# A change to a kernel

A Trainium2 kernel in raw Bass. Each change is traced through the code before it is run; then its result is given, and at the end why.

## The inputs

From the reference program:

~~~python
kernel_name = 'mk_recurrent_d2_jaxref_r8_7c6531'
~~~

The reference program's inputs, by name, type and shape:

~~~text
L0_attn_qkv: float32 [1, 2048, 128]
L0_attn_Wq: float32 [128, 128]
L0_attn_bq: float32 [128]
L0_attn_Wk: float32 [128, 32]
L0_attn_bk: float32 [32]
L0_attn_Wv: float32 [128, 32]
L0_attn_bv: float32 [32]
L0_attn_Wo: float32 [128, 128]
L0_attn_bo: float32 [128]
L0_attn_slopes: float32 [16]
L0_ffn_norm_weight: float32 [128]
L0_ffn_router_weight: float32 [16, 128]
L0_ffn_router_bias: float32 [16]
L0_ffn_fc1_weight: float32 [16, 512, 128]
L0_ffn_fc1_bias: float32 [16, 512]
L0_ffn_fc2_weight: float32 [16, 128, 512]
L0_ffn_fc2_bias: float32 [16, 128]
L1_attn_W_rvk: float32 [384, 128]
L1_attn_W_out: float32 [128, 128]
L1_attn_time_decay: float32 [128]
L1_attn_time_first: float32 [128]
L1_ffn_gate_w: float32 [128, 8]
L1_ffn_gate_b: float32 [8]
L1_ffn_w1: float32 [8, 128, 512]
L1_ffn_b1: float32 [8, 512]
L1_ffn_w2: float32 [8, 512, 128]
L1_ffn_b2: float32 [8, 128]
L1_ffn_ws1: float32 [128, 512]
L1_ffn_bs1: float32 [512]
L1_ffn_ws2: float32 [512, 128]
L1_ffn_bs2: float32 [128]
~~~

## The kernel

This version passes the check below. Parts that the changes do not touch are left out, as marked.

~~~python
import concourse.bass as bass
import numpy as np
from concourse import mybir
from contextlib import ExitStack
F32, BF16, U32 = mybir.dt.float32, mybir.dt.bfloat16, mybir.dt.uint32
ALU, ACT, AX = mybir.AluOpType, mybir.ActivationFunctionType, mybir.AxisListType
T, D, P = 2048, 128, 128
TT = T // P
QC = 512
NCH = T // QC
TPC = QC // P
EPS = 1e-5
H, KVH, DH = 16, 4, 8
G = H // KVH
SCALE = float(DH) ** -0.5
BLK = 32
BIAS_ROWS = 8
KROWS = 3 * BLK
HIDDEN = -1e30
E0, F0 = 16, 512
CAP = T // E0
FT = F0 // P
# ... lines 23 to 28 stand in the diff
TOPK_FROM, TOPK_EVERY, TOKENS_TAKE, QUADS_PER_STEP = 20, 2, 9, 0.9
NEG_BIG = -1e38
# ... lines 31 to 58 left out
        for _ in range(min(n, n_max - done)):
# ... lines 60 to 85 left out
        for at, step in list(late):
# ... lines 87 to 104 left out
MAX_BANKS = (0, 1, 7)
SIDE = ("v", "route", "turn_max", "turn_out", "routeT", "token_of", "fc1", "take", "hidden", "fc2", "y", "wT", "attnT", "s0", "xn1")
def two_layers(nc, x_d, Wq_d, bq_d, Wk_d, bk_d, Wv_d, bv_d, Wo_d, bo_d, slopes_d, nw_d, rw_d, rb_d, fc1_d, fc1b_d,
# ... lines 108 to 114 left out
    with ExitStack() as ctx:
        def sb(name, shape, dt=F32):
            return ctx.enter_context(nc.sbuf_tensor(name, shape, dt))
        def sem(name):
            return ctx.enter_context(nc.semaphore(name))
        def scratch(name, shape, dt=F32):
            return nc.dram_tensor(name, shape, dt, kind="Internal").ap()
        bank = [ctx.enter_context(nc.psum_tensor(f"bank{i}", [P, QC], F32)) for i in range(8)]
        q_parts_d = scratch("q_parts_d", (NCH, 3, D, QC), BF16)
        k_parts_d = scratch("k_parts_d", (NCH, 3, KVH * DH, QC), BF16)
        bias_d = scratch("bias_d", (NCH, 6, 3, H, QC), BF16)
        rows_d = scratch("rows_d", (4, T), BF16)
# ... lines 127 to 137 stand in the diff
        routeT = sb("routeT", [P, TT * ACCW])
# ... lines 139 to 156 left out
        hid_bias = sb("hid_bias", [P, E0 * FT + E1 * FT + FT])
        ident = sb("ident", [P, P])
# ... lines 159 to 162 left out
        zeros = sb("zeros", [P, ACCW])
# ... lines 164 to 172 left out
        probs = sb("probs", [P, TT, E0])
# ... lines 174 to 183 stand in the diff
        in_segment = sb("in_segment", [CAP, E0], U32)
        token_f = sb("token_f", [CAP, E0])
        token_of = sb("token_of", [CAP, E0], U32)
        part_max = sb("part_max", [P, 3, G, TPC, NCH])
        neg_max = sb("neg_max", [P, 2, G * TPC])
        max_part = sb("max_part", [G * TPC, 2, 3, P], BF16)
# ... lines 190 to 197 stand in the diff
        gb_rows = sb("gb_rows", [P, E1])
        decay = sb("decay", [D, 1])
# ... lines 200 to 206 stand in the diff
            v = arena[:, lo:lo + n]
            return v if len(shape) == 1 else v.rearrange("p (a b) -> p a b", a=shape[0])
        q_f, q_rest = part(0, 2, QC), part(1024, 2, QC)
        q_part = part(2048, 1536).bitcast(BF16).rearrange("p (i a t) -> p i a t", i=2, a=3)
        KD = KVH * DH
        k_f, k_rest = part(3584, 2, QC)[0:KD], part(4608, 2, QC)[0:KD]
        k_part = part(5632, 1536)[0:KD].bitcast(BF16).rearrange("p (i a t) -> p i a t", i=2, a=3)
# ... lines 214 to 220 stand in the diff
        fc1_raw, fc2_raw = part(6144, 2, F0), part(7168, 2, F0)
        fc1T, fc2T = part(8192, F0), part(9216, F0)
        wrvk_raw, wout_raw = part(6144, 3, P), part(6528, P)
# ... lines 224 to 229 left out
        lay1 = q_stack[:, :, :, :].rearrange("p c h t -> p (c h t)").bitcast(F32)
        lay1k = k_stack[:, :, :].rearrange("p h t -> p (h t)").bitcast(F32)
        w1 = lay1[:, 0:4096].rearrange("p (e f) -> p e f", e=E1)
        w2 = lay1[:, 4096:8192].rearrange("p (e f) -> p e f", e=E1 * FT)
        ws1 = lay1[:, 8192:8704]
        ws2 = lay1[:, 8704:9216].rearrange("p (e f) -> p e f", e=FT)
# ... lines 236 to 241 stand in the diff
        v_T = part(4096, T)
# ... lines 243 to 250 stand in the diff
        slope_rest = sb("slope_rest", [H, 2])
# ... lines 252 to 255 left out
        hi_b = routeT[0:H, 384:432].bitcast(BF16).rearrange("p (n a b) -> p n a b", n=2, a=3)
        lo_b = routeT[0:H, 512:896].bitcast(BF16).rearrange("p (n a b) -> p n a b", n=2, a=3)
        by_segment = routeT[0:NCH * E0, 0:QC]
# ... lines 259 to 264 stand in the diff
        weights_in = sem("weights_in")
# ... lines 266 to 323 left out
        sums_in = sem("sums_in")
# ... lines 325 to 330 stand in the diff
        rvk_ready = sem("rvk_ready")
        gate_ps = sem("gate_ps")
        gate_diff_ready = sem("gate_diff_ready")
        gate_exp_ready = sem("gate_exp_ready")
# ... lines 335 to 342 stand in the diff
        y1_read = sem("y1_read")
        decay_ready = sem("decay_ready")
        w_ready = sem("w_ready")
        exps_wanted = sem("exps_wanted")
        exps_ready = sem("exps_ready")
        rwkv_ready = sem("rwkv_ready")
        s1_ps = sem("s1_ps")
        silu1_ready = sem("silu1_ready")
        x2_ready = sem("x2_ready")
        x2_out = sem("x2_out")
        dve_step = sem("dve_step")
# ... lines 354 to 361 stand in the diff
            def load_x(i):
# ... lines 363 to 391 left out
            for dst, src in loads:
                sp.dma_start(dst, src).then_inc(weights_in, 16)
            for c in range(NCH):
# ... lines 395 to 416 left out
                sp.wait_ge(bias_out[c], 32)
# ... lines 418 to 423 stand in the diff
                sp.dma_start(fc1_raw[:, e % 2, :].rearrange("p (a d) -> p a d", a=FT),
# ... lines 425 to 430 left out
            for kind, n in order:
# ... lines 432 to 453 left out
                elif kind == "f0":
                    sp.wait_ge(scattered, 16 * E0)
# ... lines 456 to 467 stand in the diff
                sp.dma_start(out_v[:, TPC * i:TPC * (i + 1), :], x[:, TPC * i:TPC * (i + 1), :]).then_inc(x2_out, 16)
            sp.wait_ge(x2_out, 16 * NCH)
        @block.gpsimd
        def _(pool):
            steps = [0]
            def link(ins):
                steps[0] += 1
                ins.then_inc(pool_step, 1)
                pool.wait_ge(pool_step, steps[0])
# ... lines 477 to 479 left out
            def positions(out, step, mult):
                return pool.iota(out, pattern=[[step, out.shape[1]]], base=0, channel_multiplier=mult,
                                 allow_small_or_imprecise_dtypes=True)
            link(pool.memset(ident[:, :], 0.0))
            pool.affine_select(out=ident[:, :], in_=ident[:, :], compare_op=ALU.not_equal, fill=1.0, base=0,
                               pattern=[[-1, P]], channel_multiplier=1).then_inc(ident_ready, 1)
            positions(i_hi, P, 0)
            positions(i_lo, 1, 0).then_inc(positions_ready, 1)
            pool.memset(minus_half[:, :], -0.5)
            for n in range(NCH):
# ... lines 490 to 498 left out
                elif n == 1:
# ... lines 500 to 505 left out
                    pool.tensor_copy(ident_b[:, :], ident[:, :]).then_inc(consts_ready, 1)
                elif n == 2:
                    pool.wait_ge(const_rows_out, 16)
                    for a in range(3):
# ... lines 510 to 512 left out
                        pool.dma_start(k_stack[r + 2:r + 8, :, :],
                                       rows_d[2:3, :].unsqueeze(1).broadcast_to([6, KVH, T])).then_inc(const_in, 16)
# ... lines 515 to 524 left out
            pool.memset(combine[:, :, :], 1.0)
            positions(iota8[:, :], 1, 0)
# ... lines 527 to 532 stand in the diff
            pool.wait_ge(xn_ready, TT)
            pool.wait_ge(rrms_ready, 1)
            link(pool.tensor_tensor(x_route, xn[:, :, :], nw_rows[:, :].unsqueeze(1).broadcast_to([P, TT, D]),
# ... lines 536 to 545 left out
            for kind, n in order:
                if kind == "token_of":
                    pool.wait_ge(side_read, side_at["token_of", 0])
                    for e in range(E0):
                        pool.indirect_dma_start(
                            in_segment[:, e:e + 1], None, cand_at_d,
                            bass.IndirectOffsetOnAxis(ap=row_of[:, e:e + 1], axis=0)).then_inc(in_segment_in, 16)
# ... lines 553 to 556 left out
                elif kind == "gather":
                    if n >= BATCH:
                        pool.wait_ge(side_read, side_at["y", n - BATCH])
                    pool.indirect_dma_start(
                        taken[:, n % BATCH, :], None, table_d,
                        bass.IndirectOffsetOnAxis(ap=token_of[:, n:n + 1], axis=0)).then_inc(taken_in[n % BATCH], 16)
                elif kind == "scatter":
# ... lines 564 to 566 left out
                    pool.indirect_dma_start(
                        sums_d, bass.IndirectOffsetOnAxis(ap=token_of[:, n:n + 1], axis=0), weighted[:, n % 2, :], None,
                        compute_op=ALU.add).then_inc(scattered, 16)
                elif kind == "s0":
# ... lines 571 to 576 stand in the diff
            def link(ins):
                steps[0] += 1
                ins.then_inc(act_step, 1)
                act.wait_ge(act_step, steps[0])
            def bias_hi(c):
                if c >= 2:
                    act.wait_ge(bias_out[c - 2], 32)
                for n in range(2):
                    last = act.activation(
                        hi_w[:, c % 2, n].rearrange("h a (i t) -> h a i t", i=TPC),
                        hi_b[:, n, :, TPC * c:TPC * (c + 1)].unsqueeze(3).broadcast_to([H, 3, TPC, P]), ACT.Copy)
                last.then_inc(hi_ready, 1)
            for c in range(NCH):
                act.wait_ge(turned_ps, c + 1)
                act.activation(xnT[:, QC * c:QC * (c + 1)], bank[c % 2][:, :], ACT.Copy).then_inc(xnT_ready, 1)
# ... lines 592 to 597 left out
                last.then_inc(q_f_ready, 1)
# ... lines 599 to 601 left out
                last.then_inc(k_f_ready, 1)
# ... lines 603 to 617 left out
            def evacuate(kind, n, out, in_):
                act.wait_ge(side_ps, side_at[kind, n])
                act.activation(out, in_, ACT.Copy).then_inc(side_read, 1)
            for kind, n in order:
# ... lines 622 to 629 left out
                elif kind == "pv" and n == last_quad[quads[n][0]]:
# ... lines 631 to 634 left out
                    act.activation(out_sb[:, k % 2, :], bank[5][:, :], ACT.Copy).then_inc(out_sb_ready, 1)
                elif kind == "route":
                    act.wait_ge(shifted_ready, 1)
                    act.activation(probs[:, :, :], probs[:, :, :], ACT.Exp).then_inc(exp0_ready, 1)
# ... lines 639 to 646 left out
                elif kind == "gelu":
                    act.wait_ge(side_read, side_at["hidden", BATCH * (n + 1) - 1])
# ... lines 649 to 655 stand in the diff
                elif kind == "attnT":
# ... lines 657 to 659 left out
            for n in range(3):
                for i in range(NCH):
                    act.wait_ge(rvk_ps, NCH * n + i + 1)
                    dst = (k_T, v_T, r_T)[n][:, QC * i:QC * (i + 1)]
# ... lines 664 to 666 left out
            act.activation(w_col[:, :], decay[:, :], ACT.Exp).then_inc(w_ready, 1)
            act.wait_ge(gate_diff_ready, 1)
            act.activation(sm1[:, 1, :], sm1[:, 0, :], ACT.Exp).then_inc(gate_exp_ready, 1)
            for i in range(NCH):
# ... lines 671 to 694 stand in the diff
            def link(ins):
                steps[0] += 1
                ins.then_inc(dve_step, 1)
                dve.wait_ge(dve_step, steps[0])
            def settle(s, n):
                dve.wait_ge(s, n)
            def stats(tiles):
                for t in tiles:
                    last = dve.bn_stats(bn[:, t, :], x[:, t, :])
                link(last)
                for t in tiles:
                    last = dve.bn_aggr(mv[:, t, :], bn[:, t, :])
                last.then_inc(stats_ready, 1)
# ... lines 708 to 897 left out
            link(dve.tensor_tensor(gates1[:, :, :], bank[6][:, 0:TT * E1].rearrange("p (a e) -> p a e", a=TT),
                                   gb_rows[:, :].unsqueeze(1).broadcast_to([P, TT, E1]), ALU.add))
# ... lines 900 to 968 stand in the diff
                dve.tensor_tensor(x[:, ts, :], x[:, ts, :], xn[:, ts, :], ALU.add).then_inc(x2_ready, 1)
        @block.tensor
        def _(pe):
            pe.wait_ge(ident_ready, 1)
            for c in range(NCH):
                if c >= 2:
                    pe.wait_ge(xnT_ready, c - 1)
                for a in range(TPC):
                    t = TPC * c + a
                    pe.wait_ge(xn_ready, t + 1)
                    mm = pe.transpose(bank[c % 2][:, P * a:P * (a + 1)], xn[:, t, :], ident[:, :])
                mm.then_inc(turned_ps, 1)
# ... lines 981 to 986 left out
                pe.matmul(bank[2 + c % 2][:, :], Wqp[:, :], xnT[:, ts], start=True, stop=True).then_inc(q_ps, 1)
                pe.matmul(bank[4 + c % 2][0:KD, :], Wkp[:, :], xnT[:, ts], start=True, stop=True).then_inc(k_ps, 1)
            pe.wait_ge(weights_in, 16 * N_WEIGHTS)
            pe.transpose(bank[6][:, 0:E0], rw[:, :], ident[0:E0, 0:E0]).then_inc(bias_turned, 1)
            nb = hid_bias_in.shape[0]
            pe.transpose(bank[7][:, 0:nb], hid_bias_in[:, :], ident[0:nb, 0:nb]).then_inc(bias_turned, 1)
# ... lines 993 to 1067 left out
            for kind, n in order:
# ... lines 1069 to 1083 left out
                elif kind == "exp":
# ... lines 1085 to 1098 left out
                    mm.then_inc(exp_ps, 1)
                elif kind == "pv":
# ... lines 1101 to 1106 left out
                    for j in range(G):
                        mm = pe.matmul(bank[5][BLK * j:BLK * (j + 1), lo:QC], v_aug[:, kt, g, :],
                                       probsT[:, (G * n + j) % NP, lo:QC], start=(kt == 0),
                                       stop=(kt == TPC * (c + 1) - 1))
                    mm.then_inc(pv_done, 1)
                elif kind in SIDE:
                    side(kind, n)
            pe.wait_ge(side_read, len(side_at))
            for t in range(TT):
# ... lines 1116 to 1122 stand in the diff
                    if u >= 2:
# ... lines 1124 to 1170 stand in the diff
                    mm = pe.matmul(bank[i][:, P * a:P * (a + 1)], tmp[:, P * t:P * (t + 1)], wT[:, 3, :],
                                   start=True, stop=True)
                mm.then_inc(s1_ps, 1)
# ... lines 1174 to 1197 left out
~~~

## The check

Each version is built for the chip and then run in the instruction-level simulator with its race detector on. The run must end, and the outputs must be finite and agree with the reference within bounds. A version can fail by a data race, a semaphore race, a deadlock, NaN or inf, wrong values, a read of memory that it has not written, or a refusal by the build. The simulator fills memory that was never written with NaN and refuses most reads of bytes that still belong to an earlier tile.

## Change 1, to the kernel above

~~~diff
--- before.py
+++ after.py
@@ -23,6 +23,9 @@
 TAB = D + E0
 ACCW = D + 1
 E1, F1 = 8, 512
+NT1 = (2 * T + E1 * (P - 1)) // P
+PER_LOAD = 3
+ROW = D + E1 + 1
 LOWEST = -3.0e38
 BATCH = 4
 ROUNDS = CAP // 8
@@ -127,11 +130,14 @@
         table_d = scratch("table_d", (T, TAB))
         cand_val_d = scratch("cand_val_d", (E0, NCH, CAP))
         cand_at_d = scratch("cand_at_d", (E0 * NCH * CAP, 1), U32)
+        rows1_d = scratch("rows1_d", (NT1 * P, ROW))
+        acc_d = [scratch(f"acc_d{i}", (T + P, D)) for i in range(2)]
         sums_d = scratch("sums_d", (T, ACCW))
         q_stack = sb("q_stack", [P, NCH, H, QC], BF16)
         k_stack = sb("k_stack", [P, KVH, T], BF16)
         x = sb("x", [P, TT, D])
-        xn = sb("xn", [P, TT, D])
+        xrow = sb("xrow", [P, TT, ROW])
+        xn = xrow[:, :, 0:D]
         xnT = sb("xnT", [P, T])
         v_aug = sb("v_aug", [P, TT, KVH, BLK])
         arena = sb("arena", [P, 16384])
@@ -174,10 +180,6 @@
         row_max = sb("row_max", [P, TT])
         row_sum = sb("row_sum", [P, TT])
         top8 = sb("top8", [NCH * E0, 8])
-        top_at = sb("top_at", [E0, CAP], U32)
-        top_at_f = sb("top_at_f", [E0, CAP])
-        past = sb("past", [E0, CAP])
-        segment_f = sb("segment_f", [E0, CAP])
         list_start = sb("list_start", [E0, 1])
         row_of = sb("row_of", [CAP, E0], U32)
         segment_of = sb("segment_of", [CAP, E0])
@@ -190,8 +192,6 @@
         max_rest = sb("max_rest", [G * TPC, 2, P])
         out_rec = sb("out_rec", [P, TPC, G])
         gates1 = sb("gates1", [P, TT, E1])
-        top1 = sb("top1", [P, TT, 8])
-        top1_at = sb("top1_at", [P, TT, 8], U32)
         combine = sb("combine", [P, TT, E1 + 1])
         b2_all = sb("b2_all", [E1 + 1, D])
         gw = sb("gw", [D, E1])
@@ -200,7 +200,20 @@
         w_col = sb("w_col", [D, 1])
         first = sb("first", [D, 1])
         sm1 = sb("sm1", [P, 4, TT])
-        hot = sb("hot", [P, 2, TT, E1])
+        before = sb("before", [P, P])
+        all_ones = sb("all_ones", [P, P])
+        not_first = sb("not_first", [P, E1, TT])
+        multiples = sb("multiples", [P, TT])
+        tiles_of = sb("tiles_of", [P, E1])
+        tiles_to = sb("tiles_to", [P, E1])
+        slot_of = sb("slot_of", [P, 2, TT], U32)
+        tile_number = sb("tile_number", [1, NT1])
+        expert_f = sb("expert_f", [1, NT1])
+        expert_of = sb("expert_of", [1, NT1], mybir.dt.int32)
+        token_number = sb("token_number", [P, TT])
+        unused_row = sb("unused_row", [P, ROW])
+        add_to = sb("add_to", [P, NT1], U32)
+        gate1 = sb("gate1", [P, NT1])
         iota8 = sb("iota8", [P, E1])
         def part(lo, *shape):
             n = int(np.prod(shape))
@@ -214,7 +227,7 @@
         shared = part(7168, 3072)[0:H].bitcast(BF16).rearrange("p (n a t) -> p n a t", n=4, a=3)
         hi_w = part(10240, 3072)[0:H].bitcast(BF16).rearrange("p (i n a t) -> p i n a t", i=2, n=2, a=3)
         x_route = part(14336, TT, D)
-        fc2b = xn[0:1, :, :].rearrange("p a d -> p (a d)")
+        fc2b = xrow[0:1, :, :].rearrange("p a d -> p (a d)")[:, 0:E0 * D]
         NP = 8
         probsT = part(0, NP, QC)
         out_tok = part(4096, TT, D)
@@ -236,6 +249,15 @@
         PP = lay1[:, 9216:9216 + T + 1]
         AA = lay1[:, 11272:11272 + T + 1]
         BB = lay1[:, 13328:13328 + T + 1]
+        n = TT * E1
+        at = [13336 + n * i for i in range(13)]
+        chosen, slot = (lay1[:, a:a + n].rearrange("p (a e) -> p a e", a=TT) for a in at[0:2])
+        tile_sum, sum_to = (lay1[:, a:a + n].rearrange("p (e a) -> p e a", e=E1) for a in at[2:4])
+        weighed = lay1[:, at[4]:at[4] + 2 * n].rearrange("p (n a e) -> p n a e", n=2, a=TT)
+        past_end = lay1[0:1, at[6]:at[6] + NT1 * E1].rearrange("p (j e) -> p j e", e=E1)
+        hot = lay1[:, at[9]:at[9] + 2 * n].rearrange("p (n a e) -> p n a e", n=2, a=TT)
+        top1 = lay1[:, at[11]:at[11] + n].rearrange("p (a e) -> p a e", a=TT)
+        top1_at = lay1[:, at[12]:at[12] + n].bitcast(U32).rearrange("p (a e) -> p a e", a=TT)
         r_T, k_T = lay1k[:, 0:T], lay1k[:, T:2 * T]
         NHS = 8
         hid1 = part(0, NHS, QC)
@@ -243,8 +265,15 @@
         keep_w, add_w = part(6144, T), part(8192, T)
         old_w, new_w = part(10240, T), part(12288, T)
         tmp = part(14336, T)
-        combineT = tmp[0:E1 + 1, :]
         tmp2 = routeT[:, 0:T]
+        combineT = tmp2[0:E1 + 1, :]
+        RG = 3
+        rows1 = lay1[:, 15384:15384 + 2 * PER_LOAD * ROW].rearrange("p (i w) -> p i w", w=ROW)
+        w1_now = xnT[:, 0:RG * F1].rearrange("p (i f) -> p i f", i=RG)
+        tileT = xnT[:, RG * F1:RG * (F1 + P)].rearrange("p (i f) -> p i f", i=RG)
+        hid_t = part(0, RG, F1)
+        y_t = part(RG * F1, 4, D)
+        acc_in = [part(6144, T), part(8192, T)]
         moe = v_aug[:, :, :, :].rearrange("p a b c -> p (a b c)")
         moe_t = moe.rearrange("p (a b) -> p a b", a=TT)
         wT = sb("wT", [P, 4, P])
@@ -259,6 +288,8 @@
         cand_val = routeT[0:NCH * E0, QC:QC + CAP]
         cand_at = routeT[0:NCH * E0, QC + CAP:QC + 2 * CAP].bitcast(U32)
         routes = routeT[0:E0, 768:768 + NCH * CAP]
+        top_at_f, past, segment_f, top_at = (routeT[0:E0, 1280 + CAP * i:1280 + CAP * (i + 1)] for i in range(4))
+        top_at = top_at.bitcast(U32)
         const_rows = routeT[0:TT, 1024:1280].bitcast(BF16).rearrange("p (n b) -> p n b", n=4)
         x_in = [sem(f"x_in{i}") for i in range(NCH)]
         wqk_in = sem("wqk_in")
@@ -325,6 +356,7 @@
         f0_ready = sem("f0_ready")
         silu0_ready = sem("silu0_ready")
         x1_ready = sem("x1_ready")
+        shared_in = sem("shared_in")
         lay1_in = sem("lay1_in")
         wT_in = sem("wT_in")
         rvk_ps = sem("rvk_ps")
@@ -335,8 +367,28 @@
         combine_ready = sem("combine_ready")
         combine_turned = sem("combine_turned")
         combineT_ready = sem("combineT_ready")
-        moe_bias_ps = sem("moe_bias_ps")
-        moe_bias_read = sem("moe_bias_read")
+        prefix_ps = sem("prefix_ps")
+        consts1_ready = sem("consts1_ready")
+        unused_ready = sem("unused_ready")
+        slots_ready = sem("slots_ready")
+        chosen_ready = sem("chosen_ready")
+        experts_known = sem("experts_known")
+        rows1_clear = sem("rows1_clear")
+        acc_clear = sem("acc_clear")
+        dispatched = sem("dispatched")
+        rows1_in = [sem(f"rows1_in{i}") for i in range(2)]
+        w1_now_ready = sem("w1_now_ready")
+        tile_turned = sem("tile_turned")
+        tileT_ready = sem("tileT_ready")
+        gate1_ready = sem("gate1_ready")
+        hid_t_ps = sem("hid_t_ps")
+        hid_t_biased = sem("hid_t_biased")
+        hid_t_ready = sem("hid_t_ready")
+        y_t_ps = sem("y_t_ps")
+        y_t_ready = sem("y_t_ready")
+        added = [sem(f"added{i}") for i in range(2)]
+        acc_in_ready = sem("acc_in_ready")
+        moe_ready = sem("moe_ready")
         hid1_ps = sem("hid1_ps")
         hid1_ready = sem("hid1_ready")
         y1_ps = sem("y1_ps")
@@ -354,8 +406,10 @@
         pool_step = sem("pool_step")
         act_step = sem("act_step")
         block = ctx.enter_context(nc.Block())
-        units1 = [(e, c) for e in range(E1 + 1) for c in range(NCH)]
         N_WEIGHTS = 17
+        MIX_PER_TILE = 2
+        expert_bias = hid_bias[:, E0 * FT:(E0 + E1) * FT].rearrange("p (e a) -> p e a", e=E1)
+        HB, YB = (0, 1, 4), (2, 3, 5)
         @block.sync
         def _(sp):
             x_v = x_d[0].rearrange("(a p) d -> p a d", p=P)
@@ -418,6 +472,12 @@
                 for a in range(3):
                     sp.dma_start(q_stack[BLK * a:BLK * a + 6, c, :, :].rearrange("n h t -> n (h t)"),
                                  bias_d[c, :, a].rearrange("n h t -> n (h t)")).then_inc(stack_in[c], 16)
+            sp.wait_ge(unused_ready, 1)
+            sp.dma_start(rows1_d.rearrange("(j p) w -> p j w", p=P),
+                         unused_row[:, :].unsqueeze(1).broadcast_to([P, NT1, ROW])).then_inc(rows1_clear, 16)
+            for i in range(2):
+                sp.dma_start(acc_d[i].rearrange("(a p) d -> p a d", p=P),
+                             zeros[:, 0:D].unsqueeze(1).broadcast_to([P, TT + 1, D])).then_inc(acc_clear, 16)
             sp.wait_ge(x_route_ready, 1)
             sp.dma_start(fc2b, fc2b_d.rearrange("(o e) d -> o (e d)", o=1)).then_inc(fc2b_in, 16)
             def load_fc1(e):
@@ -456,12 +516,24 @@
                     sp.dma_start(routeT[:, :].rearrange("p (a w) -> p a w", a=TT),
                                  sums_d.rearrange("(a p) w -> p a w", p=P)).then_inc(sums_in, 16)
             sp.wait_ge(pv_done, len(quads))
-            lay1_loads = [
-                (ws1, ws1_d), (w1, w1_d.rearrange("e d f -> d e f")),
-                (ws2, ws2_d.rearrange("(a p) d -> p a d", p=P)), (w2, w2_d.rearrange("e (a p) d -> p (e a) d", p=P)),
-            ]
-            for dst, src in lay1_loads:
-                sp.dma_start(dst, src).then_inc(lay1_in, 16)
+            sp.dma_start(ws1, ws1_d).then_inc(shared_in, 16)
+            sp.dma_start(ws2, ws2_d.rearrange("(a p) d -> p a d", p=P)).then_inc(shared_in, 16)
+            sp.dma_start(w1, w1_d.rearrange("e d f -> d e f")).then_inc(lay1_in, 16)
+            sp.dma_start(w2, w2_d.rearrange("e (a p) d -> p (e a) d", p=P)).then_inc(lay1_in, 16)
+            sp.wait_ge(dispatched, 16 * 2 * TT)
+            for i in range(NT1 // PER_LOAD):
+                if i >= 2:
+                    sp.wait_ge(gate1_ready, PER_LOAD * (i - 1))
+                    sp.wait_ge(tile_turned, PER_LOAD * (i - 1))
+                sp.dma_start(rows1[:, PER_LOAD * (i % 2):PER_LOAD * (i % 2 + 1), :],
+                             rows1_d[P * PER_LOAD * i:P * PER_LOAD * (i + 1), :].rearrange("(j p) w -> p j w", p=P)
+                             ).then_inc(rows1_in[i % 2], 16)
+            sp.wait_ge(rwkv_ready, 1)
+            for i in range(2):
+                sp.wait_ge(added[i], 16 * len(range(i, NT1, 2)))
+            for i in range(2):
+                sp.dma_start(acc_in[i].rearrange("p (a d) -> p a d", a=TT),
+                             acc_d[i][0:T].rearrange("(a p) d -> p a d", p=P)).then_inc(acc_in_ready, 16)
             out_v = out_d[0].rearrange("(a p) d -> p a d", p=P)
             for i in range(NCH):
                 sp.wait_ge(x2_ready, i + 1)
@@ -527,6 +599,17 @@
             pool.iota(list_start[:, :], pattern=[[0, 1]], base=0, channel_multiplier=NCH * CAP,
                       allow_small_or_imprecise_dtypes=True).then_inc(list_start_ready, 1)
             link(pool.memset(zeros[:, :], 0.0))
+            link(pool.memset(unused_row[:, :], 0.0))
+            pool.iota(unused_row[:, ROW - 1:ROW], pattern=[[0, 1]], base=T, channel_multiplier=1,
+                      allow_small_or_imprecise_dtypes=True).then_inc(unused_ready, 1)
+            positions(token_number[:, :], P, 1)
+            positions(multiples[:, :], P, 0)
+            positions(tile_number[:, :], 1, 0)
+            link(pool.memset(all_ones[:, :], 1.0))
+            link(pool.memset(not_first[:, :, :], 1.0))
+            pool.memset(not_first[:, :, 0:1], 0.0)
+            pool.affine_select(out=before[:, :], in_=all_ones[:, :], compare_op=ALU.is_gt, fill=0.0, base=0,
+                               pattern=[[1, P]], channel_multiplier=-1).then_inc(consts1_ready, 1)
             pool.dma_start(sums_d.rearrange("(a p) w -> p a w", p=P),
                            zeros[:, :].unsqueeze(1).broadcast_to([P, TT, ACCW])).then_inc(sums_zero, 16)
             pool.wait_ge(weights_in, 16 * N_WEIGHTS)
@@ -571,6 +654,21 @@
                     ts = slice(TPC * n, TPC * (n + 1))
                     pool.wait_ge(stats_ready, 2 * NCH - n)
                     inverse_root(rstd[:, ts], mv[:, ts, 1], ts).then_inc(rstd_ready, 1)
+            pool.wait_ge(slots_ready, 1)
+            pool.wait_ge(rows1_clear, 16)
+            for n in range(2):
+                for t in range(TT):
+                    pool.indirect_dma_start(
+                        rows1_d, bass.IndirectOffsetOnAxis(ap=slot_of[:, n, t:t + 1], axis=0), xrow[:, t, :], None
+                    ).then_inc(dispatched, 16)
+            pool.wait_ge(acc_clear, 32)
+            for j in range(NT1):
+                pool.wait_ge(y_t_ready, j + 1)
+                if j >= 2:
+                    pool.wait_ge(added[j % 2], 16 * (j // 2))
+                pool.indirect_dma_start(
+                    acc_d[j % 2], bass.IndirectOffsetOnAxis(ap=add_to[:, j:j + 1], axis=0), y_t[:, j % 4, :], None,
+                    compute_op=ALU.add).then_inc(added[j % 2], 16)
         @block.scalar
         def _(act):
             steps = [0]
@@ -649,7 +747,7 @@
                     act.activation(hidden0, hidden0, ACT.Gelu).then_inc(gelu0_ready, 1)
                 elif kind == "silu0":
                     act.wait_ge(f0_ready, 1)
-                    act.activation(routeT[:, 0:T], xn[:, :, :].rearrange("p a d -> p (a d)"), ACT.Silu
+                    act.activation(routeT[:, 0:T].rearrange("p (a d) -> p a d", a=TT), xn[:, :, :], ACT.Silu
                                    ).then_inc(silu0_ready, 1)
                 elif kind == "wT":
                     evacuate(kind, n, wT[:, :, :].rearrange("p a d -> p (a d)"), bank[6][:, :])
@@ -671,24 +769,58 @@
                 act.wait_ge(combine_turned, i + 1)
                 act.activation(combineT[:, QC * i:QC * (i + 1)], bank[i][0:E1 + 1, :], ACT.Copy
                                ).then_inc(combineT_ready, 1)
-            exps_at = 8
-            for n, (e, c) in enumerate(units1):
-                if n == exps_at:
-                    act.wait_ge(exps_wanted, 1)
-                    act.activation(old_w, old_w, ACT.Exp)
-                    act.activation(new_w, new_w, ACT.Exp)
-                    act.activation(keep_w, keep_w, ACT.Exp)
-                    act.activation(add_w, add_w, ACT.Exp).then_inc(exps_ready, 1)
+            for c in range(NCH):
                 for a in range(FT):
-                    u = n * FT + a
+                    u = c * FT + a
                     act.wait_ge(hid1_ps, u + 1)
-                    if n >= 2:
-                        act.wait_ge(y1_ps, n - 1)
-                    b = E0 * FT + e * FT + a
+                    if c >= 2:
+                        act.wait_ge(y1_ps, c - 1)
+                    b = E0 * FT + E1 * FT + a
                     act.activation(hid1[:, u % NHS, :], bank[u % 4][:, :], ACT.Gelu, bias=hid_bias[:, b:b + 1]
                                    ).then_inc(hid1_ready, 1)
-            act.wait_ge(y1_read, len(units1))
-            act.activation(moe, moe, ACT.Silu).then_inc(silu1_ready, 1)
+            act.wait_ge(exps_wanted, 1)
+            act.activation(old_w, old_w, ACT.Exp)
+            act.activation(new_w, new_w, ACT.Exp)
+            act.activation(keep_w, keep_w, ACT.Exp)
+            act.activation(add_w, add_w, ACT.Exp).then_inc(exps_ready, 1)
+            act.wait_ge(lay1_in, 32)
+            act.wait_ge(y1_ps, NCH)
+            def take_w1(j):
+                e = act.value_load(expert_of[0:1, j:j + 1], min_val=0, max_val=E1 - 1)
+                if j >= RG:
+                    act.wait_ge(hid_t_ps, j - RG + 1)
+                act.activation(w1_now[:, j % RG, :], w1[:, bass.ds(e, 1), :].rearrange("p o f -> p (o f)"), ACT.Copy
+                               ).then_inc(w1_now_ready, 1)
+            def take_tile(j):
+                act.wait_ge(tile_turned, j + 1)
+                if j >= RG:
+                    act.wait_ge(hid_t_ps, j - RG + 1)
+                act.activation(tileT[:, j % RG, :], bank[6 + j % 2][:, 0:P], ACT.Copy
+                               ).then_inc(tileT_ready, 1)
+            def give(j):
+                act.wait_ge(gate1_ready, j + 1)
+                act.wait_ge(y_t_ps, j + 1)
+                if j >= 4:
+                    act.wait_ge(added[j % 2], 16 * (j // 2 - 1))
+                act.activation(y_t[:, j % 4, :], bank[YB[j % 3]][:, 0:D], ACT.Copy, scale=gate1[:, j:j + 1]
+                               ).then_inc(y_t_ready, 1)
+            take_w1(0)
+            take_w1(1)
+            take_tile(0)
+            for j in range(NT1):
+                if j + 2 < NT1:
+                    take_w1(j + 2)
+                if j + 1 < NT1:
+                    take_tile(j + 1)
+                act.wait_ge(hid_t_biased, j + 1)
+                act.activation(hid_t[:, j % RG, :], hid_t[:, j % RG, :], ACT.Gelu).then_inc(hid_t_ready, 1)
+                if j:
+                    give(j - 1)
+            give(NT1 - 1)
+            for i in range(NCH):
+                act.wait_ge(moe_ready, i + 1)
+                act.activation(moe[:, QC * i:QC * (i + 1)], moe[:, QC * i:QC * (i + 1)], ACT.Silu
+                               ).then_inc(silu1_ready, 1)
         @block.vector
         def _(dve):
             steps = [0]
@@ -900,69 +1032,143 @@
             for t in range(TT):
                 last = dve.max(top1[:, t, :], gates1[:, t, :])
             link(last)
+            dve.tensor_tensor(sm1[:, 0, :], top1[:, :, 1], top1[:, :, 0], ALU.subtract).then_inc(gate_diff_ready, 1)
             for t in range(TT):
-                dve.max_index(top1_at[:, t, :], top1[:, t, :], gates1[:, t, :])
-            dve.tensor_tensor(sm1[:, 0, :], top1[:, :, 1], top1[:, :, 0], ALU.subtract).then_inc(gate_diff_ready, 1)
-            settle(gate_diff_ready, 1)
+                last = dve.max_index(top1_at[:, t, :], top1[:, t, :], gates1[:, t, :])
+            link(last)
             for n in range(2):
                 link(dve.tensor_copy(row_max[:, :], top1_at[:, :, n]))
                 link(dve.tensor_tensor(hot[:, n, :, :], iota8[:, :].unsqueeze(1).broadcast_to([P, TT, E1]),
                                        over_tiles(row_max[:, :], E1), ALU.is_equal))
+            dve.tensor_tensor(chosen[:, :, :], hot[:, 0, :, :], hot[:, 1, :, :], ALU.add).then_inc(chosen_ready, 1)
             dve.wait_ge(gate_exp_ready, 1)
             link(dve.tensor_scalar(sm1[:, 2, :], sm1[:, 1, :], 1.0, None, ALU.add))
             link(dve.reciprocal(sm1[:, 2, :], sm1[:, 2, :]))
             link(dve.tensor_tensor(sm1[:, 3, :], sm1[:, 1, :], sm1[:, 2, :], ALU.mult))
-            link(dve.tensor_tensor(hot[:, 0, :, :], hot[:, 0, :, :], over_tiles(sm1[:, 2, :], E1), ALU.mult))
-            link(dve.tensor_tensor(hot[:, 1, :, :], hot[:, 1, :, :], over_tiles(sm1[:, 3, :], E1), ALU.mult))
-            dve.tensor_tensor(combine[:, :, 0:E1], hot[:, 0, :, :], hot[:, 1, :, :], ALU.add).then_inc(combine_ready, 1)
+            dve.tensor_tensor(weighed[:, 0, :, :], hot[:, 0, :, :], over_tiles(sm1[:, 2, :], E1), ALU.mult)
+            link(dve.tensor_tensor(weighed[:, 1, :, :], hot[:, 1, :, :], over_tiles(sm1[:, 3, :], E1), ALU.mult))
+            dve.tensor_tensor(combine[:, :, 0:E1], weighed[:, 0, :, :], weighed[:, 1, :, :], ALU.add
+                              ).then_inc(combine_ready, 1)
             settle(combine_ready, 1)
-            for i in range(NCH):
-                dve.wait_ge(moe_bias_ps, i + 1)
-                dve.tensor_copy(moe[:, QC * i:QC * (i + 1)], bank[4 + i % 2][:, :]).then_inc(moe_bias_read, 1)
-            settle(moe_bias_read, NCH)
+            dve.wait_ge(consts1_ready, 1)
+            dve.tensor_copy(xrow[:, :, D:D + E1], combine[:, :, 0:E1])
+            dve.tensor_copy(xrow[:, :, ROW - 1], token_number[:, :])
+            over_slots = lambda v: v.unsqueeze(2).broadcast_to([P, E1, TT])
+            dve.wait_ge(prefix_ps, 1)
+            link(dve.tensor_copy(tile_sum[:, :, :], bank[7][:, P:2 * P].rearrange("p (a e) -> p e a", a=TT)))
+            link(dve.tensor_tensor_scan(sum_to[:, :, :].rearrange("p e a -> p (e a)"),
+                                        not_first[:, :, :].rearrange("p e a -> p (e a)"),
+                                        tile_sum[:, :, :].rearrange("p e a -> p (e a)"), 0.0, ALU.mult, ALU.add))
+            link(dve.tensor_tensor(weighed[:, 0].rearrange("p a e -> p (a e)").rearrange("p (e a) -> p e a", a=TT),
+                                   over_slots(sum_to[:, :, TT - 1]), multiples[:, :].unsqueeze(1).broadcast_to([P, E1, TT]),
+                                   ALU.is_gt))
+            link(dve.tensor_reduce(tiles_of[:, :],
+                                   weighed[:, 0].rearrange("p a e -> p (a e)").rearrange("p (e a) -> p e a", a=TT),
+                                   AX.X, ALU.add))
+            link(dve.tensor_tensor_scan(tiles_to[:, :], all_ones[:, 0:E1], tiles_of[:, :], 0.0, ALU.mult, ALU.add))
+            link(dve.tensor_tensor(tiles_of[:, :], tiles_to[:, :], tiles_of[:, :], ALU.subtract))
+            link(dve.tensor_tensor(sum_to[:, :, :], sum_to[:, :, :], tile_sum[:, :, :], ALU.subtract))
+            link(dve.scalar_tensor_tensor(sum_to[:, :, :], over_slots(tiles_of[:, :]), float(P), sum_to[:, :, :],
+                                          ALU.mult, ALU.add))
+            link(dve.tensor_tensor(slot[:, :, :], bank[7][:, 0:P].rearrange("p (a e) -> p a e", a=TT),
+                                   sum_to[:, :, :].rearrange("p e a -> p a e"), ALU.add))
+            link(dve.tensor_tensor(weighed[:, :, :, :], hot[:, :, :, :],
+                                   slot[:, :, :].unsqueeze(1).broadcast_to([P, 2, TT, E1]), ALU.mult))
+            link(dve.tensor_reduce(sm1[:, 0:2, :], weighed[:, :, :, :], AX.X, ALU.add))
+            dve.tensor_copy(slot_of[:, :, :], sm1[:, 0:2, :]).then_inc(slots_ready, 1)
+            link(dve.tensor_tensor(past_end[:, :, :], tile_number[:, :].unsqueeze(2).broadcast_to([1, NT1, E1]),
+                                   tiles_to[0:1, :].unsqueeze(1).broadcast_to([1, NT1, E1]), ALU.is_ge))
+            link(dve.tensor_reduce(expert_f[:, :], past_end[:, :, :], AX.X, ALU.add))
+            link(dve.tensor_scalar(expert_f[:, :], expert_f[:, :], float(E1 - 1), None, ALU.min))
+            dve.tensor_copy(expert_of[:, :], expert_f[:, :]).then_inc(experts_known, 1)
             def wkv():
                 dve.wait_ge(w_ready, 1)
                 dve.wait_ge(rvk_ready, 3 * NCH)
                 yield link(dve.tensor_scalar(w_col[:, :], w_col[:, :], -1.0, None, ALU.mult))
-                yield link(dve.tensor_tensor_scan(PP[:, 1:T + 1], w_col[:, :].broadcast_to([P, T]), k_T, NEG_BIG,
-                                                  ALU.add, ALU.max))
-                yield link(dve.scalar_tensor_tensor(tmp, k_T, first[:, :], PP[:, 0:T], ALU.add, ALU.max))
-                yield link(dve.tensor_tensor(old_w, PP[:, 0:T], tmp, ALU.subtract))
-                yield link(dve.scalar_tensor_tensor(new_w, k_T, first[:, :], tmp, ALU.add, ALU.subtract))
-                yield link(dve.scalar_tensor_tensor(keep_w, PP[:, 0:T], w_col[:, :], PP[:, 1:T + 1], ALU.add,
-                                                    ALU.subtract))
-                yield dve.tensor_tensor(add_w, k_T, PP[:, 1:T + 1], ALU.subtract).then_inc(exps_wanted, 1)
-                yield dve.wait_ge(exps_ready, 1)
-                yield link(dve.tensor_tensor(tmp, add_w, v_T, ALU.mult))
-                yield link(dve.tensor_tensor_scan(AA[:, 1:T + 1], keep_w, tmp, 0.0, ALU.mult, ALU.add))
-                yield link(dve.tensor_tensor_scan(BB[:, 1:T + 1], keep_w, add_w, 0.0, ALU.mult, ALU.add))
-                yield link(dve.tensor_tensor(tmp, old_w, AA[:, 0:T], ALU.mult))
-                yield link(dve.tensor_tensor(keep_w, new_w, v_T, ALU.mult))
-                yield link(dve.tensor_tensor(tmp, tmp, keep_w, ALU.add))
-                yield link(dve.tensor_tensor(tmp2, old_w, BB[:, 0:T], ALU.mult))
-                yield link(dve.tensor_tensor(tmp2, tmp2, new_w, ALU.add))
-                for i in range(NCH):
-                    yield link(dve.reciprocal(tmp2[:, QC * i:QC * (i + 1)], tmp2[:, QC * i:QC * (i + 1)]))
-                yield link(dve.tensor_tensor(tmp, tmp, tmp2, ALU.mult))
-                yield dve.tensor_tensor(tmp, tmp, r_T, ALU.mult).then_inc(rwkv_ready, 1)
+                pieces = [slice(QC * i, QC * (i + 1)) for i in range(NCH)]
+                after = lambda v, c: v[:, c.start + 1:c.stop + 1]
+                for c in pieces:
+                    yield link(dve.tensor_tensor_scan(after(PP, c), w_col[:, :].broadcast_to([P, QC]), k_T[:, c],
+                                                      PP[:, c.start:c.start + 1], ALU.add, ALU.max))
+                for c in pieces:
+                    yield link(dve.scalar_tensor_tensor(tmp[:, c], k_T[:, c], first[:, :], PP[:, c], ALU.add, ALU.max))
+                for c in pieces:
+                    yield link(dve.tensor_tensor(old_w[:, c], PP[:, c], tmp[:, c], ALU.subtract))
+                for c in pieces:
+                    yield link(dve.scalar_tensor_tensor(new_w[:, c], k_T[:, c], first[:, :], tmp[:, c], ALU.add,
+                                                        ALU.subtract))
+                for c in pieces:
+                    yield link(dve.scalar_tensor_tensor(keep_w[:, c], PP[:, c], w_col[:, :], after(PP, c), ALU.add,
+                                                        ALU.subtract))
+                for c in pieces:
+                    last = dve.tensor_tensor(add_w[:, c], k_T[:, c], after(PP, c), ALU.subtract)
+                    if c is pieces[-1]:
+                        yield last.then_inc(exps_wanted, 1)
+                    else:
+                        yield last
+                yield "exps"
+                dve.wait_ge(exps_ready, 1)
+                for c in pieces:
+                    yield link(dve.tensor_tensor(tmp[:, c], add_w[:, c], v_T[:, c], ALU.mult))
+                for sums, in_ in ((AA, tmp), (BB, add_w)):
+                    for c in pieces:
+                        yield link(dve.tensor_tensor_scan(after(sums, c), keep_w[:, c], in_[:, c],
+                                                          sums[:, c.start:c.start + 1], ALU.mult, ALU.add))
+                for c in pieces:
+                    yield link(dve.tensor_tensor(tmp2[:, c], old_w[:, c], BB[:, c], ALU.mult))
+                for c in pieces:
+                    yield link(dve.tensor_tensor(tmp2[:, c], tmp2[:, c], new_w[:, c], ALU.add))
+                for c in pieces:
+                    for h in (c.start, c.start + QC // 2):
+                        v = tmp2[:, h:h + QC // 2]
+                        yield link(dve.reciprocal(v, v))
+                for c in pieces:
+                    yield link(dve.tensor_tensor(tmp[:, c], old_w[:, c], AA[:, c], ALU.mult))
+                for c in pieces:
+                    yield link(dve.tensor_tensor(keep_w[:, c], new_w[:, c], v_T[:, c], ALU.mult))
+                for c in pieces:
+                    yield link(dve.tensor_tensor(tmp[:, c], tmp[:, c], keep_w[:, c], ALU.add))
+                for c in pieces:
+                    yield link(dve.tensor_tensor(tmp[:, c], tmp[:, c], tmp2[:, c], ALU.mult))
+                for c in pieces:
+                    last = dve.tensor_tensor(tmp[:, c], tmp[:, c], r_T[:, c], ALU.mult)
+                    yield last.then_inc(rwkv_ready, 1) if c is pieces[-1] else last
             mixing = wkv()
-            for n, (e, c) in enumerate(units1):
-                if n not in (7, 8, 9):
+            for c in range(NCH):
+                for _ in range(7):
+                    if next(mixing, None) == "exps":
+                        break
+                dve.wait_ge(y1_ps, c + 1)
+                dve.tensor_copy(moe[:, QC * c:QC * (c + 1)], bank[4 + c % 2][:, :]).then_inc(y1_read, 1)
+            settle(y1_read, NCH)
+            dve.wait_ge(experts_known, 1)
+            for j in range(NT1):
+                e = dve.value_load(expert_of[0:1, j:j + 1], min_val=0, max_val=E1 - 1)
+                i = j // PER_LOAD
+                dve.wait_ge(rows1_in[i % 2], 16 * (i // 2 + 1))
+                r = rows1[:, PER_LOAD * (i % 2) + j % PER_LOAD, :]
+                dve.tensor_copy(add_to[:, j:j + 1], r[:, ROW - 1:ROW])
+                dve.tensor_copy(gate1[:, j:j + 1], r[:, D:D + E1][:, bass.ds(e, 1)]).then_inc(gate1_ready, 1)
+                dve.wait_ge(hid_t_ps, j + 1)
+                if j >= RG:
+                    dve.wait_ge(y_t_ps, j - RG + 1)
+                dve.tensor_tensor(hid_t[:, j % RG, :].rearrange("p (a t) -> p a t", a=FT),
+                                  bank[HB[j % 3]][:, :].rearrange("p (a t) -> p a t", a=FT),
+                                  expert_bias[:, bass.ds(e, 1), :].rearrange("p o a -> p (o a)").unsqueeze(2)
+                                  .broadcast_to([P, FT, P]), ALU.add).then_inc(hid_t_biased, 1)
+                for _ in range(MIX_PER_TILE):
                     next(mixing, None)
-                dve.wait_ge(y1_ps, n + 1)
-                y = bank[4 + n % 2]
-                for a in range(TPC):
-                    t = TPC * c + a
-                    s = combine[:, t, e:e + 1]
-                    last = dve.scalar_tensor_tensor(moe_t[:, t, :], y[:, P * a:P * (a + 1)], s, moe_t[:, t, :],
-                                                    ALU.mult, ALU.add)
-                last.then_inc(y1_read, 1)
-                settle(y1_read, n + 1)
             for _ in mixing:
                 pass
-            dve.wait_ge(silu1_ready, 1)
+            settle(rwkv_ready, 1)
+            dve.wait_ge(acc_in_ready, 32)
+            for i in range(NCH):
+                c = slice(QC * i, QC * (i + 1))
+                link(dve.tensor_tensor(moe[:, c], moe[:, c], acc_in[0][:, c], ALU.add))
+                dve.tensor_tensor(moe[:, c], moe[:, c], acc_in[1][:, c], ALU.add).then_inc(moe_ready, 1)
             for i in range(NCH):
                 ts = slice(TPC * i, TPC * (i + 1))
+                dve.wait_ge(silu1_ready, i + 1)
                 dve.wait_ge(s1_ps, i + 1)
                 link(dve.tensor_tensor(xn[:, ts, :], bank[i][:, :].rearrange("p (a d) -> p a d", a=TPC),
                                        moe_t[:, ts, :], ALU.mult))
@@ -1116,7 +1322,6 @@
                 mm = pe.matmul(bank[6][:, E1 * t:E1 * (t + 1)], xnT[:, P * t:P * (t + 1)], gw[:, :],
                                start=True, stop=True)
             mm.then_inc(gate_ps, 1)
-            pe.wait_ge(lay1_in, 16 * 4)
             for n in range(3):
                 for i in range(NCH):
                     u = NCH * n + i
@@ -1124,47 +1329,81 @@
                         pe.wait_ge(rvk_ready, u - 1)
                     pe.matmul(bank[4 + i % 2][:, :], wT[:, (2, 1, 0)[n], :], xnT[:, QC * i:QC * (i + 1)],
                               start=True, stop=True).then_inc(rvk_ps, 1)
+            pe.wait_ge(consts1_ready, 1)
+            pe.wait_ge(chosen_ready, 1)
+            picks = chosen[:, :, :].rearrange("p a e -> p (a e)")
+            pe.matmul(bank[7][:, 0:P], before[:, :], picks, start=True, stop=True)
+            pe.matmul(bank[7][:, P:2 * P], all_ones[:, :], picks, start=True, stop=True).then_inc(prefix_ps, 1)
             pe.wait_ge(combine_ready, 1)
             for i in range(NCH):
                 for a in range(TPC):
                     t = TPC * i + a
                     mm = pe.transpose(bank[i][0:E1 + 1, P * a:P * (a + 1)], combine[:, t, :], ident[:, :])
                 mm.then_inc(combine_turned, 1)
+            pe.wait_ge(shared_in, 32)
             pe.wait_ge(rvk_ready, 3 * NCH)
-            for i in range(NCH):
-                pe.wait_ge(combineT_ready, i + 1)
-                if i >= 2:
-                    pe.wait_ge(moe_bias_read, i - 1)
-                for a in range(TPC):
-                    t = TPC * i + a
-                    mm = pe.matmul(bank[4 + i % 2][:, P * a:P * (a + 1)], combineT[:, P * t:P * (t + 1)], b2_all[:, :],
-                                   start=True, stop=True)
-                mm.then_inc(moe_bias_ps, 1)
-            pe.wait_ge(moe_bias_read, NCH)
-            def second(n):
-                e, c = units1[n]
-                w = w2[:, FT * e:FT * (e + 1), :] if e < E1 else ws2
-                pe.wait_ge(hid1_ready, FT * (n + 1))
-                if n >= 2:
-                    pe.wait_ge(y1_read, n - 1)
+            pe.wait_ge(combineT_ready, NCH)
+            def second(c):
+                pe.wait_ge(hid1_ready, FT * (c + 1))
+                if c >= 2:
+                    pe.wait_ge(y1_read, c - 1)
                 for t in range(TPC):
+                    out = bank[4 + c % 2][:, P * t:P * (t + 1)]
                     for a in range(FT):
-                        mm = pe.matmul(bank[4 + n % 2][:, P * t:P * (t + 1)],
-                                       hid1[:, (n * FT + a) % NHS, P * t:P * (t + 1)], w[:, a, :],
-                                       start=(a == 0), stop=(a == FT - 1))
+                        pe.matmul(out, hid1[:, (c * FT + a) % NHS, P * t:P * (t + 1)], ws2[:, a, :],
+                                  start=(a == 0), stop=False)
+                    mm = pe.matmul(out, combineT[:, P * (TPC * c + t):P * (TPC * c + t + 1)], b2_all[:, :],
+                                   start=False, stop=True)
                 mm.then_inc(y1_ps, 1)
-            for n, (e, c) in enumerate(units1):
-                w = w1[:, e, :] if e < E1 else ws1
+            for c in range(NCH):
                 for a in range(FT):
-                    u = n * FT + a
+                    u = c * FT + a
                     if u >= 4:
                         pe.wait_ge(hid1_ready, u - 3)
-                    pe.matmul(bank[u % 4][:, :], w[:, P * a:P * (a + 1)], xnT[:, QC * c:QC * (c + 1)],
+                    pe.matmul(bank[u % 4][:, :], ws1[:, P * a:P * (a + 1)], xnT[:, QC * c:QC * (c + 1)],
                               start=True, stop=True).then_inc(hid1_ps, 1)
-                if n:
-                    second(n - 1)
-            second(len(units1) - 1)
+                if c:
+                    second(c - 1)
+            second(NCH - 1)
+            pe.wait_ge(y1_read, NCH)
+            pe.wait_ge(slots_ready, 1)
+            pe.wait_ge(experts_known, 1)
+            pe.wait_ge(lay1_in, 32)
+            def turn_tile(j):
+                i = j // PER_LOAD
+                pe.wait_ge(rows1_in[i % 2], 16 * (i // 2 + 1))
+                if j >= 2:
+                    pe.wait_ge(tileT_ready, j - 1)
+                pe.transpose(bank[6 + j % 2][:, 0:P],
+                             rows1[:, PER_LOAD * (i % 2) + j % PER_LOAD, 0:D], ident[:, :]).then_inc(tile_turned, 1)
+            def products(j):
+                e = pe.value_load(expert_of[0:1, j:j + 1], min_val=0, max_val=E1 - 1)
+                pe.wait_ge(hid_t_ready, j + 1)
+                if j >= 3:
+                    pe.wait_ge(y_t_ready, j - 2)
+                w = w2.rearrange("p (e a) d -> p e a d", a=FT)
+                for a in range(FT):
+                    mm = pe.matmul(bank[YB[j % 3]][:, 0:D], hid_t[:, j % RG, P * a:P * (a + 1)],
+                                   w[:, bass.ds(e, 1), a, :].rearrange("p o d -> p (o d)"),
+                                   start=(a == 0), stop=(a == FT - 1))
+                mm.then_inc(y_t_ps, 1)
+            turn_tile(0)
+            for j in range(NT1):
+                if j + 1 < NT1:
+                    turn_tile(j + 1)
+                pe.wait_ge(w1_now_ready, j + 1)
+                pe.wait_ge(tileT_ready, j + 1)
+                if j >= 3:
+                    pe.wait_ge(hid_t_biased, j - 2)
+                for a in range(FT):
+                    mm = pe.matmul(bank[HB[j % 3]][:, P * a:P * (a + 1)], w1_now[:, j % RG, P * a:P * (a + 1)],
+                                   tileT[:, j % RG, :], start=True, stop=True)
+                mm.then_inc(hid_t_ps, 1)
+                if j:
+                    products(j - 1)
+            products(NT1 - 1)
             pe.wait_ge(rwkv_ready, 1)
+            pe.wait_ge(y_t_ready, NT1)
             for i in range(NCH):
                 for a in range(TPC):
                     t = TPC * i + a
~~~

### Trace

1. Hunks in order.
- Constants: NT1 = (4096+1016)//128 = 39, PER_LOAD 3, ROW 137.
- DRAM `rows1_d`, `acc_d[0..1]`; `xn` becomes a view of `xrow`.
- `top_at`, `top_at_f`, `past`, `segment_f` move into routeT; `top1`, `top1_at`, `hot` into lay1.
- New small SBUF tensors, `expert_of` among them.
- `fc2b` is the first 2048 flat elements of xrow partition 0.
- lay1 views at 13336+128i; `rows1` at 15384; `w1_now`, `tileT` in xnT; `hid_t`, `y_t`, `acc_in` in arena; `combineT` moves to tmp2.
- New semaphores; banks HB (0,1,4), YB (2,3,5).
- SP: clears, split weight loads, row loads, acc loads.
- Pool: constants, dispatch scatter, accumulate scatter.
- ACT: silu0 view, shared expert, exps, take_w1/take_tile/give, silu per chunk.
- DVE: routing, slots, chunked wkv, per-tile loop.
- PE: prefix matmuls in bank 7, shared expert, per-tile loop.

2. lay1 layout. BB is 13328..15376 inclusive. The views at[0..12] run from 13336 to 15000, inside BB[8..1672). `rows1` is 15384..16206, under 16384 and past BB. BB[:, 0] at 13328 is untouched. Do the BB scans overwrite live routing data? They are DVE instructions after the "exps" yield, and the DVE routing code stands before them with `link` waits. `chosen` is read by PE; DVE waited `prefix_ps`. Closed.

3. Are the lay1 views free of q_stack readers? DVE's first writes follow the read of bank[6] gates, produced after all pv matmuls on PE; the `gate_ps` wait is in lines left out. w1/w2 loads follow `sp.wait_ge(pv_done, len(quads))`.

4. The wkv generator count. Before "exps": 1 + 4·6 = 25 yields, so "exps" is the 26th. With 7 per chunk: c=0 takes 1..7, c=1 8..14, c=2 15..21, c=3 22..26 and breaks. `exps_wanted` is raised at yield 25, before `dve.wait_ge(y1_ps, 4)`. ACT waits `exps_wanted` after all 16 gelus, which need y1_ps up to 2 only. PE second(2) needs y1_read 1, second(3) needs y1_read 2, both given before. No cycle.

5. Chunked wkv hazards. Every step is linked except the `add_w` pieces 0..2 and the last multiply. `add_w` is read by ACT after `exps_wanted` on the last piece of the same engine; that increment marks the completion of piece 3, issued on DVE's strict FIFO queue as the Trainium skill page "PSUM — Partial Sum Buffer" describes it. The final `tmp` multiplies read tmp written by linked steps. The first scan's initial value PP[:, 0] depends on lines left out.

6. `combineT` in routeT. ACT writes it after `combine_turned`; PE reads it in second(c). DVE rewrites tmp2 only after `settle(y1_read, NCH)`, which follows `y1_ps` 4. Closed by that settle. Earlier routeT use (silu0 output, read by DVE toward xn1) precedes `combine_ready` through the DVE chain, partly left out.

7. `expert_of` on ACT. It is written by `dve.tensor_copy(expert_of[:, :], expert_f[:, :]).then_inc(experts_known, 1)`. DVE waits `experts_known` before its `value_load`; PE waits it too. ACT's `take_w1(0)` does `act.value_load(expert_of[0:1, 0:1])` with no such wait. Is it ordered through another semaphore? ACT has waited `exps_wanted` 1, incremented by a DVE instruction issued after many `link` waits, and `y1_ps` 4, which follows `y1_read` 2 from DVE. The first linked wkv instruction follows the `expert_of` copy on the same FIFO queue, and its completion is awaited. The copy itself is not waited by DVE until after the chunk loop. The order thus rests on later DVE instructions completing after an earlier one; the skill gives the queue as strict FIFO, and an increment on the last instruction of a group is the kernel's pattern throughout (`last.then_inc`). Closed on that footing.

8. Dispatch. `xrow[:, :, D:D+E1]` and column 136 are written by unlinked DVE copies, followed by linked steps and `slots_ready`. Pool waits `slots_ready` and `rows1_clear`. The copy from `combine` follows `settle(combine_ready, 1)`. All 137 columns are written. The 32 scatters into `rows1_d` go with no wait between them. The slots are unique, so the bytes are disjoint, but the destination pattern names the whole `rows1_d`; how the detector views that is not shown, and the Trainium skill does not say. The passing scatter into `sums_d` has its waits left out.

9. `dispatched`: 32 DMAs, waited at the full 512. `rows1_in[i%2]`: load i waits `gate1_ready` and `tile_turned` ≥ 3(i−1), the readers of load i−2 (tiles up to 3i−4, count 3i−3). DVE waited rows1_in for load i−2 before those. 13 loads cover 39 tiles. `add_to` copy precedes the `gate1_ready` instruction on DVE. Later write of `xn` follows `acc_in_ready`, after `dispatched`. Closed.

10. fc2b. It covers flat 0..2047 of xrow partition 0, after `x_route_ready`, as before clobbering xn until rewritten. Gate columns are written later. `zeros` for `acc_d`: linked on Pool before `unused_ready`.

11. xnT reuse. `w1_now` is 0..1536, `tileT` 1536..1920. ACT writes after `y1_ps` 4; second(3) is issued after the last xnT matmul, and the Trainium skill page "TensorE: Matmul & The Clock Gate" states matmuls end in program order. `hid_t` and `y_t` (0..2048) alias hid1 slots 0..3; DVE writes hid_t after y1_ps 4. y_t is written after `y_t_ps`. Closed.

12. Banks. Bank 7: matmul two's start clears bits only; data of matmul one stays. PE transposes into bank 7 after `slots_ready`. Bank 6 gates were read earlier. HB[j%3] is rewritten after `hid_t_biased` j−2; four start=True matmuls in one bank on disjoint columns do not accumulate. YB after `y_t_ready` j−2. Banks 0..3 first reuse: gelu reads done, since second(3) waited `hid1_ready` 16. In second(c) each column group closes before the next start. Final s1 matmuls wait `y_t_ready` 39; banks 0,1 follow `hid_t_ready` via products.

13. `added`. Pool issues scatter j after `added[j%2]` ≥ 16(j//2), so one in flight on each semaphore. ACT give(j) waits 16(j//2−1): j=4 waits 16, scatter 0 done, slot 0 free. Can scatter j−2's increments race the wait? Scatter j−2 was issued after Pool waited the same value, so the increments are ordered. SP waits 320 and 304. Indices in one tile are unique, unused rows going to T+p.

14. hid_t ring. DVE write j waits `y_t_ps` j−2, products(j−3) done. Gelu follows `hid_t_biased`. Cycle test: ACT give(j−1) needs products(j−1), issued after PE's hid matmul j, which needs take_tile(j), issued earlier. take_w1(j+2) needs hid_t_ps j, done. turn_tile(j+1) needs load (j+1)//3, requiring gate1_ready 3(i−1) ≤ j−2. No cycle.

15. `acc_in` aliases keep_w/add_w; SP waits `rwkv_ready`. The `moe` adds: chunk i's first add reads moe from copies settled by `y1_read`. Slot arithmetic: prefix over partitions p<m, plus earlier tiles, plus 128·start tile; total tiles ≤ 39. `multiples` covers 16 tiles, sufficient. Overflow tiles take expert 7 with gate 0. Values agree.

16. New operands. In products(), `w[:, bass.ds(e,1), a, :]` is the moving operand with a register offset; whether the builder allows it is not shown. Space: xrow grows 576 bytes, new tensors about 2.7 KiB, removed about 4 KiB.

17. Weighing. No printed line gives a certain fault. The riskiest new access is ACT's `value_load` of `expert_of`, closed through `act.wait_ge(exps_wanted, 1)` and DVE order; next are the unserialised scatters and register-indexed operands. The forecast is a pass.

Verdict before the run: it passes the check (chance of passing: 57 in 100).

### Result

The version passed the check.

## Why change 1 passed

A near version failed with a data race:

~~~text
PsumBankConflict: PSUM bank conflict (core 0): Activation READ(bank6) and the earlier PE WRITE(bank6) both use PSUM bank 6, partitions 0-31, and nothing orders them: the earlier instruction is PE instruction #3060 and engine Activation is only synchronized with PE instructions through #3059.
Prior Instruction I-12502 :  PE Matmult wait:S[rows1_in0]>=16 out=[dt.float32@bank6_set+128:[[512, 128], [1, 128]]] in=[dt.float32@ident_set:[[128, 128], [1, 128]], dt.float32@q_stack_set+15521:[[16384, 128], [1, 128]]] start_tensor_calc=True stop_tensor_calc=True is_transpose=True tile_size=(128, 128) tile_position=(0, 0)  update:S[tile_turned]++1
[cut]
~~~

From that version to this one:

~~~diff
--- before.py
+++ after.py
@@ -796,5 +796,5 @@
                 if j >= RG:
                     act.wait_ge(hid_t_ps, j - RG + 1)
-                act.activation(tileT[:, j % RG, :], bank[6][:, P * (j % 4):P * (j % 4 + 1)], ACT.Copy
+                act.activation(tileT[:, j % RG, :], bank[6 + j % 2][:, 0:P], ACT.Copy
                                ).then_inc(tileT_ready, 1)
             def give(j):
@@ -1373,7 +1373,7 @@
                 i = j // PER_LOAD
                 pe.wait_ge(rows1_in[i % 2], 16 * (i // 2 + 1))
-                if j >= 4:
-                    pe.wait_ge(tileT_ready, j - 3)
-                pe.transpose(bank[6][:, P * (j % 4):P * (j % 4 + 1)],
+                if j >= 2:
+                    pe.wait_ge(tileT_ready, j - 1)
+                pe.transpose(bank[6 + j % 2][:, 0:P],
                              rows1[:, PER_LOAD * (i % 2) + j % PER_LOAD, 0:D], ident[:, :]).then_inc(tile_turned, 1)
             def products(j):
~~~

The tightest place is the hand-over of transposed tiles from PE to ACT. The Trainium skill page "PSUM — Partial Sum Buffer" gives the rule: two engines may not touch one bank and quadrant at once, even on disjoint columns. The message applies the same rule.

The near version kept four tiles in `bank[6][:, P * (j % 4):P * (j % 4 + 1)]`. I-12502 writes bank6 at +128 from q_stack at +15521, which is 15384 + 137, row 1 of `rows1`. With the wait `S[rows1_in0]>=16`, which only the first load's tiles use, that identifies `turn_tile(1)`. PE issues it after `turn_tile(0)` with no wait on ACT. The reader is likely `take_tile(0)`, which waits only `tile_turned` 1 and so is ordered through #3059, not #3060.

This version uses `bank[6 + j % 2][:, 0:P]`, so tile 1 goes to bank 7 while ACT reads bank 6. Reuse of a bank is held by `pe.wait_ge(tileT_ready, j - 1)`: for j = 2 the count 1 means `take_tile(0)` has finished reading bank 6. ACT's read follows its own transpose through `act.wait_ge(tile_turned, j + 1)`. DVE's earlier reads of bank 7 are ordered by `pe.wait_ge(slots_ready, 1)`.

The pass is a simulator result; a chip run is not run.

The trace in hindsight. The right outcome was reached without the deciding check. Step 12 covered only the first use of banks 6 and 7, never the alternation or `pe.wait_ge(tileT_ready, j - 1)`; step 17 ranked `expert_of` riskiest.

Step 5: "linked except the `add_w` pieces 0..2" is false; all four are unlinked, piece 3 incrementing `exps_wanted`.

Step 16: "about 2.7 KiB" is false; the fourteen new tensors sum to 3184 bytes per partition.

Steps 3, 5, 6 and 8 rested in part on left-out lines. Step 12's "Bank 6 gates were read earlier" did not: the linked read into `gates1` is printed and precedes `slots_ready`. The result settles, for build and simulator only, that the register-indexed operands, the unserialised scatters and ACT's read of `expert_of` are accepted.

To carry over. When a change adds a ring in PSUM that PE fills while ACT or DVE drains it, check that consecutive trips land in different banks (or quadrants), not merely different columns, unless PE waits for the previous trip's read before it writes the next. Check also that the write reusing a bank follows a wait whose count means that the read that last used it has finished.
